# A change to a kernel

A Trainium2 kernel in raw Bass for eight cores. Each change is traced through the code before it is run; then its result is given, and at the end why.

## The inputs

From the reference program:

~~~python
kernel_name = 'mk_decoder_postln_d1_seqx_r8_7a4528'
~~~

The reference program's inputs, by name, type and shape, before any split over the cores:

~~~text
x: float32 [4, 256, 512]
ctx_4096: float32 [4, 1601, 512]
L0_attn_wq: float32 [512, 6144]
L0_attn_wkv: float32 [512, 8256]
L0_attn_wo: float32 [4096, 512]
L0_xattn_Wq: float32 [512, 512]
L0_xattn_bq: float32 [512]
L0_xattn_Wk: float32 [512, 512]
L0_xattn_bk: float32 [512]
L0_ffn_w_gate: float32 [256, 512]
L0_ffn_s_wgate: float32 [256]
L0_ffn_w_up: float32 [256, 512]
L0_ffn_s_wup: float32 [256]
L0_ffn_w_down: float32 [512, 256]
L0_ffn_s_wdown: float32 [512]
L0_ffn_inv_gate: float32 [512]
L0_ffn_inv_up: float32 [512]
L0_ffn_inv_inter: float32 [256]
~~~

## The kernel

This version passes the check below. Parts that the changes do not touch are left out, as marked.

~~~python
from contextlib import ExitStack
import concourse.bass as bass
from concourse import mybir
ALU = mybir.AluOpType
ACT = mybir.ActivationFunctionType
F32 = mybir.dt.float32
F32R = mybir.dt.float32r
BF16 = mybir.dt.bfloat16
AX_X = mybir.AxisListType.X
CORES = 8
P = 128
B, S, D = 4, 256, 512
HALVES = CORES // B
ROWS = S // HALVES
DC = D // P
H, DH = 32, 128
PAIRS = H // 2
DQ = 192
SCALE = DQ ** -0.5
NEG = -1e30
CTX = 1601
KEY_TILES = -(-CTX // P)
KEYS = KEY_TILES * P
CHUNKS = 4
TILES_OF = [KEY_TILES // CHUNKS] * (CHUNKS - 1) + [KEY_TILES - (CHUNKS - 1) * (KEY_TILES // CHUNKS)]
FIRST_TILE = [sum(TILES_OF[:j]) for j in range(CHUNKS)]
CHUNK_AT = [P * t for t in FIRST_TILE]
VALID = [P * t for t in TILES_OF[:-1]] + [CTX - CHUNK_AT[-1]]
WIDTHS = [w + w % 2 for w in VALID]
XSCALE = D ** -0.5
FI = 256
QMAX = 127.0
MAGIC = 12582912.0
LIMIT = 10.0
EPS = 1e-5
PIECE = 1024
RAW = 8
CTX_FIRST = 3
CTX_PIECES = -(-DC * sum(WIDTHS) // PIECE)
ROW_PIECES = (KEY_TILES + 1) // 2
def stream_order():
    by_turn = [[("q", 0), ("k", 0), ("v", 0)]]
    for p in range(PAIRS):
        now = [(m, p + 1) for m in "qkv"] if p + 1 < PAIRS else [("rows", j) for j in range(3)]
        now.append(("o", p))
        if CTX_FIRST <= p < CTX_FIRST + CTX_PIECES:
            now.append(("cols", p - CTX_FIRST))
        by_turn.append(now)
    last = [("xq", 0), ("xq", 1), ("xk", 0), ("xk", 1)] + [("rows", j) for j in range(3, ROW_PIECES)]
    return by_turn, last + [("ffn", j) for j in range(3)]
BY_TURN, LAST = stream_order()
ORDER = [k for now in BY_TURN for k in now] + LAST
INDEX = {k: n for n, k in enumerate(ORDER)}
def whole(k):
    return k in (("q", 0), ("xq", 0), ("xq", 1), ("xk", 0), ("xk", 1))
def high_engine(k):
    return None if whole(k) else "dve" if k[0] == "cols" else "act"
def low_engine(k):
    return None if whole(k) else "pool" if k[0] in ("o", "cols", "ffn") else "dve"
def count_on(engine_of, k):
    return sum(engine_of(j) == engine_of(k) for j in ORDER[:INDEX[k] + 1])
def width(k):
    if k == ("cols", CTX_PIECES - 1):
        return DC * sum(WIDTHS) - PIECE * (CTX_PIECES - 1)
    return D if k == ("rows", ROW_PIECES - 1) else PIECE
class Chain:
    def __init__(self, engine, semaphore):
        self.engine, self.semaphore, self.n = engine, semaphore, 0
    def step(self, ins):
        self.n += 1
        ins.then_inc(self.semaphore, 1)
    def settle(self):
        self.engine.wait_ge(self.semaphore, self.n)
def build(nc, x_cols, x_rows, mask_in, w_stream, ctx_cols, ctx_rows, xa_bq, xa_bk, ffn_rows, ident_in, out):
    ctx = ExitStack()
    with ctx:
        def sb(name, shape, dt):
            return ctx.enter_context(nc.sbuf_tensor(name, shape, dt))
        def sem(name):
            return ctx.enter_context(nc.semaphore(name))
        raw = sb("raw", [P, RAW, PIECE], F32)
        w_hi = sb("w_hi", [P, 8, PIECE], F32R)
        w_lo = sb("w_lo", [P, 8, PIECE], F32R)
        cols_w = DC * sum(WIDTHS)
        cols_hi = sb("cols_hi", [P, cols_w], F32R)
        cols_lo = sb("cols_lo", [P, cols_w], F32R)
        x_f = sb("x_f", [P, PIECE], F32)
        xt = sb("xt", [P, 2, PIECE], F32R)
        qkt = sb("qkt", [P, 2, 2, 3 * P], F32R)
        v = sb("v", [P, 2, 4 * P], F32)
# ... lines 91 to 93 left out
        at = sb("at", [P, 2, 2 * P], F32R)
        mask = sb("mask", [P, S], F32)
        ident = sb("ident", [P, P], F32)
        x_own = sb("x_own", [P, D], F32)
        x1 = sb("x1", [P, D], F32)
# ... lines 99 to 107 left out
        rinv = small[:, 8:12]
        bq = small[:, 12:16]
        bk = small[:, 16:20]
        mx = small[:, 20:24]
        cb = small[:, 24:25]
# ... lines 113 to 123 left out
        qsc = small[:, 56:68]
        x_f4 = x_f[:, :].rearrange("p (c t) -> p c t", c=DC)
        xt4 = xt[:, :, :].rearrange("p h (c t) -> p h c t", c=DC)
        x1t = pt[:, :].rearrange("p (c t) -> p c t", c=DC)
        qt = v[:, 0, :].rearrange("p (c t) -> p c t", c=DC)
        ptx = xt[:, :, :].rearrange("p s (h n) -> p s h n", h=2)
        qt8 = qp[:, :, :, :]
        raw_f = raw[:, :, :].rearrange("p s n -> p (s n)")
        inv_x = rows[:, 0:2 * D].rearrange("p (w d) -> p w d", w=2)
        inv_i = rows[:, 2 * D:2 * D + FI]
        s_first = 2 * D + FI
        s_ffn = [rows[:, a:a + w] for a, w in ((s_first, FI), (s_first + FI, FI), (s_first + 2 * FI, D))]
        xq = raw_f[:, 0:2 * D].rearrange("p (w d) -> p w d", w=2)
        silu = raw_f[:, 3 * D:3 * D + FI]
        in_xs = raw_f[:, 3 * D + FI:4 * D]
        x_bf = raw_f[:, 4 * D:4 * D + D // 2].bitcast(BF16)
        in_bf = raw_f[:, 5 * D:5 * D + FI // 2].bitcast(BF16)
        y = raw_f[:, 6 * D:7 * D]
        bank = [ctx.enter_context(nc.psum_tensor(f"bank{i}", [P, 512], F32)) for i in range(8)]
        o_bank, qk_bank, v_bank, t_bank, pv_bank = bank[0], bank[1:3], bank[3], bank[5], bank[6]
        s_bank = [bank[4], bank[7]]
        last_pv_bank = [pv_bank, v_bank]
        q_bank = [bank[7], bank[3], bank[1], bank[2]]
        x1t_bank = [bank[5], bank[6]]
        qp_bank = [bank[4], bank[6], bank[5], bank[0]]
        cb_bank = bank[3]
        xs_bank = [bank[1], bank[2], bank[5], bank[7]]
        early_bank, late_bank = bank[0], [bank[6], bank[1]]
        xp_bank = [bank[3], bank[4]]
        gate_t_bank, up_t_bank = [bank[1], bank[6]], [bank[2], bank[0]]
        gu_bank, dn_bank = [bank[4], bank[3]], [bank[7], bank[2]]
        idle_bank = bank[5]
        landed = [sem(f"landed{i}") for i in range(RAW)]
        consts_in = sem("consts_in")
        own_cols_in = sem("own_cols_in")
        other_cols_in = sem("other_cols_in")
        first_q_in = sem("first_q_in")
        ident_set = sem("ident_in")
        warm_set = sem("warm_set")
        zeros_set = sem("zeros_set")
        scale_done = sem("scale_done")
        half_set = sem("half_set")
        var_done = sem("var_done")
        rstd_done = sem("rstd_done")
        own_in = sem("own_in")
        x_hi = sem("x_hi")
        x_lo = sem("x_lo")
        ffn_rows_in = sem("ffn_rows_in")
        hi_done = {"act": sem("hi_by_act"), "dve": sem("hi_by_dve")}
        lo_done = {"dve": sem("lo_by_dve"), "pool": sem("lo_by_pool")}
        q_mm = sem("q_mm")
        q_out = sem("q_out")
        qk_mm = sem("qk_mm")
        qk_hi = sem("qk_hi")
        qk_lo = sem("qk_lo")
        v_mm = sem("v_mm")
        v_out = sem("v_out")
        s_mm = sem("s_mm")
        masked = sem("masked")
        exped = sem("exped")
        inverted = sem("inverted")
        normed = sem("normed")
# ... lines 186 to 228 left out
        stored = sem("stored")
        def source(k):
            if k[0] == "cols":
                return ctx_cols[k[1]][:, 0:width(k)]
            if k[0] == "rows":
                return ctx_rows[k[1]][:, 0:width(k)]
            if k[0] in "qkvo":
                return w_stream[4 * k[1] + "qkvo".index(k[0])]
            return w_stream[4 * PAIRS + {"xq": 0, "xk": 2, "ffn": 4}[k[0]] + k[1]]
        Q_SLOT, K_SLOT, V_SLOT, O_SLOT = 0, 2, 4, 6
        ROWS_IN = [(K_SLOT, (qk_mm, 2 * PAIRS - 2)), (V_SLOT, (v_mm, PAIRS - 1)), (Q_SLOT, (q_mm, PAIRS - 1)),
                   (K_SLOT + 1, (qk_mm, 2 * PAIRS)), (V_SLOT + 1, (v_mm, PAIRS)), (Q_SLOT + 1, (q_mm, PAIRS)),
                   (O_SLOT, (o_mm, PAIRS - 1))]
        def w_slot(k):
            return ROWS_IN[k[1]][0] if k[0] == "rows" else {"q": Q_SLOT, "k": K_SLOT, "v": V_SLOT, "o": O_SLOT}[k[0]] + k[1] % 2
        def parts(k):
            if k[0] in ("cols", "ffn"):
                a, w = PIECE * k[1], width(k)
                return cols_hi[:, a:a + w], cols_lo[:, a:a + w]
            return tuple(w[:, w_slot(k), split_cols(k)] for w in (w_hi, w_lo))
        def split_cols(k):
            return slice(D if k == ("k", 0) else 0, width(k))
        def raw_of(k):
            return raw[:, INDEX[k] % RAW, 0:width(k)]
        def free(k):
            if k[0] == "rows":
                return ROWS_IN[k[1]][1]
            if k[0] == "ffn":
                return xs_mm, CHUNKS
            if k[0] == "cols" or k[1] < 2:
                return None
            return {"q": (q_mm, k[1] - 1), "k": (qk_mm, 2 * (k[1] - 1)), "v": (v_mm, k[1] - 1), "o": (o_mm, k[1] - 1)}[k[0]]
        def raw_free(k):
            if k == ("k", 0):
                return qk_mm, 2
            if whole(k):
                return {"q": (q_mm, 1), "xq": (xq_mm, DC), "xk": (qp_mm, DC)}[k[0]]
            return low_count(k)
        def landing(k):
            n = INDEX[k]
            return landed[n % RAW], 16 * (n // RAW + 1)
        def high_count(k):
            return hi_done[high_engine(k)], count_on(high_engine, k)
        def low_count(k):
            return lo_done[low_engine(k)], count_on(low_engine, k)
        block = ctx.enter_context(nc.Block())
        @block.sync
        def _(sp):
            x_dram = x_cols.rearrange("p (c t) -> p c t", c=DC)
            sp.dma_start(x_f4[:, :, P:S], x_dram[:, :, P:S]).then_inc(own_cols_in, 16)
            half = PIECE // 2
            sp.dma_start(raw_of(ORDER[0])[:, 0:half], source(ORDER[0])[:, 0:half]).then_inc(first_q_in, 16)
            sp.dma_start(raw_of(ORDER[0])[:, half:PIECE], source(ORDER[0])[:, half:PIECE]).then_inc(landed[0], 16)
            sp.dma_start(x_f4[:, :, 0:P], x_dram[:, :, 0:P]).then_inc(other_cols_in, 16)
            for n, k in enumerate(ORDER):
                if n == 0:
                    continue
                if n == INDEX[("v", 0)]:
                    sp.dma_start(ident[:, :], ident_in).then_inc(ident_set, 16)
                if n == INDEX[("q", 1)]:
                    sp.dma_start(mask[:, :], mask_in).then_inc(consts_in, 16)
                    sp.dma_start(bq, xa_bq).then_inc(consts_in, 16)
                    sp.dma_start(bk, xa_bk).then_inc(consts_in, 16)
                if n == INDEX[("o", 0)]:
                    sp.dma_start(x_own[:, :], x_rows).then_inc(own_in, 16)
                if n == INDEX[("o", PAIRS // 2)]:
                    sp.dma_start(rows[:, :], ffn_rows).then_inc(ffn_rows_in, 16)
                if n >= RAW:
                    sp.wait_ge(*raw_free(ORDER[n - RAW]))
                sp.dma_start(raw_of(k), source(k)).then_inc(landed[n % RAW], 16)
            for j in range(2):
                half = slice(j * D // 2, (j + 1) * D // 2)
                sp.wait_ge(y_done, j + 1)
                sp.dma_start(out[:, half], y[:, half]).then_inc(stored, 16)
            sp.wait_ge(stored, 32)
        @block.gpsimd
        def _(pool):
            def low(k):
                hi, lo = parts(k)
                pool.wait_ge(*high_count(k))
                pool.tensor_tensor(lo, raw_of(k)[:, split_cols(k)], hi.bitcast(F32), ALU.subtract).then_inc(lo_done["pool"], 1)
            for now in BY_TURN:
                for k in now:
                    if low_engine(k) == "pool":
                        low(k)
            def deviation(n):
                pool.wait_ge(var_done, n)
                pool.tensor_tensor(rstd, var, minus_half, ALU.pow).then_inc(rstd_done, 1)
            pool.wait_ge(half_set, 1)
            deviation(1)
            pool.wait_ge(ffn_rows_in, 16)
            for j in range(3):
                k = ("ffn", j)
                pool.wait_ge(*landing(k))
                w = raw_of(k).rearrange("p (c d) -> p c d", c=PIECE // s_ffn[j].shape[-1])
                pool.tensor_tensor(w, w, s_ffn[j].unsqueeze(1).to_broadcast(w.shape), ALU.mult).then_inc(ffn_scaled, 1)
            low(("ffn", 0))
            low(("ffn", 1))
            deviation(2)
            pool.wait_ge(xb_cast, 1)
            pool.tensor_tensor(xq[:, 1, :], x_bf, inv_x[:, 1, :], ALU.mult).then_inc(smooth, 1)
            low(("ffn", 2))
            deviation(3)
        @block.scalar
        def _(act):
            def high(k):
                act.wait_ge(*(landing(k) if k[0] != "ffn" else (ffn_scaled, k[1] + 1)))
                if free(k):
                    act.wait_ge(*free(k))
                nc.scalar.copy(parts(k)[0], raw_of(k)[:, split_cols(k)]).then_inc(hi_done["act"], 1)
            def exp_scores(p):
                for h in range(2):
                    c = 2 * (p % 2) + h
                    act.wait_ge(masked, 2 * p + h + 1)
                    nc.scalar.activation(prob[:, h, :], s_bank[h][:, 0:S], ACT.Exp, bias=nbias[:, c:c + 1],
                                         scale=-1.0, accum_out=rsum[:, c:c + 1]).then_inc(exped, 1)
            def qk_high(p, h):
                act.wait_ge(qk_mm, 2 * p + h + 1)
                nc.scalar.copy(qkt[:, 0, h, :], qk_bank[h][:, 0:3 * P]).then_inc(qk_hi, 1)
            def q_copy(p):
                act.wait_ge(q_mm, p + 1)
                nc.scalar.copy(q_rows[:, :], v_bank[:, 0:S]).then_inc(q_out, 1)
            def v_copy(p):
                act.wait_ge(v_mm, p + 1)
                nc.scalar.copy(v[:, p % 2, :], v_bank[:, :]).then_inc(v_out, 1)
            def pt_copy(p):
                act.wait_ge(t_mm, p + 1)
                nc.scalar.copy(pt[:, :], t_bank[:, :]).then_inc(pt_out, 1)
            def at_high(p):
                act.wait_ge(pv_mm, p + 1)
                nc.scalar.copy(at[:, 0, :], pv_bank[:, 0:2 * P]).then_inc(at_hi, 1)
            def at_high_last(h):
                act.wait_ge(pv_mm, PAIRS + h)
                nc.scalar.copy(at[:, 0, h * P:(h + 1) * P], last_pv_bank[h][:, 0:P]).then_inc(at_hi, 1)
            act.wait_ge(warm_set, 1)
            nc.scalar.activation(warm[:, 1:2], warm[:, 0:1], ACT.Exp)
            act.wait_ge(own_cols_in, 16)
            act.wait_ge(other_cols_in, 16)
            nc.scalar.copy(xt[:, 0, :], x_f[:, :]).then_inc(x_hi, 1)
            high(("k", 0))
            q_copy(0)
            high(("v", 0))
            for p in range(PAIRS):
                mine = [k for k in BY_TURN[p + 1] if high_engine(k) == "act"]
                if p > 0:
                    exp_scores(p - 1)
                    q_copy(p)
                if p == 1:
                    high(("o", 0))
                if p == 0:
                    qk_high(p, 0)
                    high(mine[0])
                    qk_high(p, 1)
                    high(mine[1])
                    v_copy(p)
                    high(mine[2])
                    continue
                high(mine[0])
                high(mine[1])
                qk_high(p, 0)
                high(mine[2])
                qk_high(p, 1)
                pt_copy(p - 1)
                high(mine[3])
                if p + 1 < PAIRS:
                    v_copy(p)
                    at_high(p - 1)
                else:
                    at_high(p - 1)
                    exp_scores(p)
                    v_copy(p)
            pt_copy(PAIRS - 1)
            at_high_last(0)
            at_high_last(1)
            high(("rows", 3))
            high(("rows", 4))
            for j in range(2):
                act.wait_ge(x1t_mm, j + 1)
                nc.scalar.copy(x1t[:, 2 * j:2 * j + 2, :].rearrange("p c t -> p (c t)"), x1t_bank[j][:, 0:S])\
                    .then_inc(x1t_out, 1)
            high(("rows", 5))
            act.wait_ge(consts_in, 48)
            for c in range(DC):
                act.wait_ge(xq_mm, c + 1)
                nc.scalar.activation(qt[:, c, :], q_bank[c][:, 0:P], ACT.Identity, bias=bq[:, c:c + 1])\
                    .then_inc(xq_out, 1)
            high(("rows", 6))
            for c in range(DC):
                act.wait_ge(qp_mm, c + 1)
                nc.scalar.copy(qp[:, 0, c, :], qp_bank[c][:, 0:P]).then_inc(qp_hi, 1)
            act.wait_ge(pad_set, 1)
            def exp_context(j):
                g = j // 2
                act.wait_ge(xb_done, g + 1)
                nc.scalar.activation(xs[:, CHUNK_AT[j]:CHUNK_AT[j] + VALID[j]], xs_bank[j][:, 0:VALID[j]], ACT.Exp,
                                     bias=xbias[:, g:g + 1], scale=XSCALE,
                                     accum_out=xsums[:, j:j + 1]).then_inc(x_exp, 1)
            def xp_high(j):
                act.wait_ge(xt_mm, j + 1)
                if j >= 2:
                    act.wait_ge(xpv_mm, j - 1)
                w = TILES_OF[j] * P
                nc.scalar.copy(ptx[:, j % 2, 0, 0:w], xp_bank[j % 2][:, 0:w]).then_inc(xp_hi, 1)
            exp_context(0)
            exp_context(1)
            xp_high(0)
# ... lines 435 to 439 left out
            xp_high(2)
            high(("ffn", 0))
            xp_high(3)
            high(("ffn", 1))
            high(("ffn", 2))
            act.wait_ge(magic_set, 1)
            nc.scalar.activation(warm[:, 1:2], warm[:, 0:1], ACT.Silu)
            act.wait_ge(scale_done, 1)
            for j in range(2):
                half = xq[:, 0, j * S:(j + 1) * S]
                nc.scalar.activation(half, half, ACT.Identity, bias=magic, scale=qsc[:, 1:2]).then_inc(quant_gate, 1)
            for j in range(2):
                act.wait_ge(gate_t_mm, j + 1)
# ... lines 453 to 460 left out
        def _(dve):
            ch = Chain(dve, step)
            def high(k):
                dve.wait_ge(*landing(k))
                if free(k):
                    dve.wait_ge(*free(k))
                nc.vector.tensor_copy(parts(k)[0], raw_of(k)[:, split_cols(k)]).then_inc(hi_done["dve"], 1)
            def low(k):
                hi, lo = parts(k)
                dve.wait_ge(*high_count(k))
                nc.vector.tensor_tensor(lo, raw_of(k)[:, split_cols(k)], hi.bitcast(F32), ALU.subtract).then_inc(lo_done["dve"], 1)
            def mask_scores(p):
                for h in range(2):
                    c = 2 * (p % 2) + h
                    dve.wait_ge(s_mm, 2 * p + h + 1)
                    sc = s_bank[h][:, 0:S]
                    nc.vector.tensor_tensor_reduce(sc, sc, mask[:, :], -SCALE, 3.0e38, ALU.add, ALU.min,
                                                   nbias[:, c:c + 1]).then_inc(masked, 1)
            def normalise(p):
                for h in range(2):
                    c = 2 * (p % 2) + h
                    dve.wait_ge(exped, 2 * p + h + 1)
                    nc.vector.reciprocal(rinv[:, c:c + 1], rsum[:, c:c + 1]).then_inc(inverted, 1)
                    dve.wait_ge(inverted, 2 * p + h + 1)
                    nc.vector.tensor_scalar(prob[:, h, :], prob[:, h, :], rinv[:, c:c + 1], None, ALU.mult)\
                        .then_inc(normed, 1)
            def qk_low(p, h):
                dve.wait_ge(qk_hi, 2 * p + h + 1)
                nc.vector.tensor_tensor(qkt[:, 1, h, :], qk_bank[h][:, 0:3 * P], qkt[:, 0, h, :].bitcast(F32),
                                        ALU.subtract).then_inc(qk_lo, 1)
            def at_low(p):
                dve.wait_ge(at_hi, p + 1)
                nc.vector.tensor_tensor(at[:, 1, :], pv_bank[:, 0:2 * P], at[:, 0, :].bitcast(F32),
                                        ALU.subtract).then_inc(at_lo, 1)
            nc.vector.memset(zeros[:, :], 0.0).then_inc(zeros_set, 1)
            nc.vector.memset(warm, 0.0).then_inc(warm_set, 1)
            nc.vector.memset(minus_half, -0.5).then_inc(half_set, 1)
            nc.vector.memset(neg_magic, -MAGIC)
            nc.vector.memset(magic, MAGIC).then_inc(magic_set, 1)
            nc.vector.memset(xs[:, CTX:KEYS], 0.0).then_inc(pad_set, 1)
            dve.wait_ge(x_hi, 1)
            nc.vector.tensor_tensor(xt[:, 1, :], x_f[:, :], xt[:, 0, :].bitcast(F32), ALU.subtract).then_inc(x_lo, 1)
            low(("k", 0))
            low(("v", 0))
            dve.wait_ge(consts_in, 48)
            for p in range(PAIRS):
                mine = [k for k in BY_TURN[p + 1] if low_engine(k) == "dve"]
                if p > 1:
                    mask_scores(p - 1)
                if p > 0:
                    normalise(p - 1)
                if p == 0:
                    qk_low(p, 0)
                    low(mine[0])
                    qk_low(p, 1)
                    low(mine[1])
                    mask_scores(p)
                    low(mine[2])
                    continue
                low(mine[0])
                low(mine[1])
                qk_low(p, 0)
                low(mine[2])
                qk_low(p, 1)
                for k in BY_TURN[p + 1]:
                    if high_engine(k) == "dve":
                        high(k)
                at_low(p - 1)
            mask_scores(PAIRS - 1)
            normalise(PAIRS - 1)
            for h in range(2):
                dve.wait_ge(at_hi, PAIRS + h)
                nc.vector.tensor_tensor(at[:, 1, h * P:(h + 1) * P], last_pv_bank[h][:, 0:P],
                                        at[:, 0, h * P:(h + 1) * P].bitcast(F32), ALU.subtract).then_inc(at_lo, 1)
            norms = [0]
            def scaled(dst, src):
                return nc.vector.tensor_scalar(dst, src, mv[:, 0:1], rstd, ALU.subtract, ALU.mult)
            def part_stats(j, src):
                ch.settle()
                ch.step(nc.vector.bn_stats(stats[:, 6 * j:6 * j + 6], src))
            def moments(n_parts):
                ch.settle()
                ch.step(nc.vector.bn_aggr(mv, stats[:, 0:6 * n_parts]))
                ch.settle()
                nc.vector.tensor_scalar(var, mv[:, 1:2], EPS, None, ALU.add).then_inc(var_done, 1)
                norms[0] += 1
                dve.wait_ge(rstd_done, norms[0])
            HALF_ROW = [slice(j * D // 2, (j + 1) * D // 2) for j in range(2)]
            dve.wait_ge(o_mm, PAIRS)
            part_stats(0, o_bank[:, :])
            moments(1)
            for half in HALF_ROW:
                scaled(x1[:, half], o_bank[:, half]).then_inc(x1_done, 1)
            low(("rows", 3))
            low(("rows", 4))
            low(("rows", 5))
            low(("rows", 6))
            for c in range(DC):
                dve.wait_ge(qp_hi, c + 1)
                nc.vector.tensor_tensor(qp[:, 1, c, :], qp_bank[c][:, 0:P], qp[:, 0, c, :].bitcast(F32),
                                        ALU.subtract).then_inc(qp_lo, 1)
            dve.wait_ge(cb_mm, 1)
            ch.step(nc.vector.tensor_scalar(cb, cb_bank[:, 0:1], XSCALE, None, ALU.mult))
            def chunk_max(j):
                dve.wait_ge(xs_mm, j + 1)
                ch.step(nc.vector.reduce_max(mx[:, j:j + 1], xs_bank[j][:, 0:VALID[j]], AX_X))
            def group_bias(g):
                ch.settle()
                ch.step(nc.vector.reduce_max(gmax[:, g:g + 1], mx[:, 2 * g:2 * g + 2], AX_X))
                ch.settle()
                ch.step(nc.vector.tensor_scalar(gmax[:, g:g + 1], gmax[:, g:g + 1], XSCALE, cb, ALU.mult, ALU.add))
                ch.settle()
                nc.vector.tensor_tensor(xbias[:, g:g + 1], cb, gmax[:, g:g + 1], ALU.subtract).then_inc(xb_done, 1)
            def xp_low(j):
                dve.wait_ge(xp_hi, j + 1)
                w = TILES_OF[j] * P
                nc.vector.tensor_tensor(ptx[:, j % 2, 1, 0:w], xp_bank[j % 2][:, 0:w],
                                        ptx[:, j % 2, 0, 0:w].bitcast(F32), ALU.subtract).then_inc(xp_lo, 1)
            chunk_max(0)
            chunk_max(1)
# ... lines 581 to 589 left out
            ch.settle()
            nc.vector.tensor_scalar(gneg, gmax, xtop, None, ALU.subtract).then_inc(gneg_done, 1)
            xp_low(2)
            xp_low(3)
# ... lines 594 to 608 left out
            ch.settle()
            for j, half in enumerate(HALF_ROW):
                dve.wait_ge(xpv_mm, 5 + j)
                ch.step(nc.vector.scalar_tensor_tensor(x2[:, half], late_bank[j][:, 0:D // 2], gw[:, 1:2], x2[:, half],
                                                       ALU.mult, ALU.add))
                part_stats(j, x2[:, half])
            moments(2)
            scaled(x_bf, x2[:, :]).then_inc(xb_cast, 1)
# ... lines 617 to 619 left out
            def scale_of(x_, k):
                scale, recip, amax = qsc[:, 2 * k:2 * k + 1], qsc[:, 2 * k + 1:2 * k + 2], qsc[:, 6 + k:7 + k]
                ch.settle()
                ch.step(nc.vector.tensor_reduce(amax, x_, AX_X, ALU.max, apply_absolute_value=True))
                ch.settle()
                ch.step(nc.vector.tensor_scalar(scale, amax, 1.0 / QMAX, 1e-8, ALU.mult, ALU.max))
                ch.settle()
                return nc.vector.reciprocal(recip, scale)
            def quantise(x_, k):
                return nc.vector.tensor_scalar(x_, x_, qsc[:, 2 * k + 1:2 * k + 2], MAGIC, ALU.mult, ALU.add)
# ... lines 630 to 632 left out
            ch.settle()
            for half in HALF_ROW:
                quantise(xq[:, 1, half], 1).then_inc(quant_up, 1)
            for j in range(2):
                dve.wait_ge(up_t_mm, j + 1)
# ... lines 638 to 650 left out
            quantise(in_xs, 2).then_inc(qi_done, 1)
            for j, half in enumerate(HALF_ROW):
                dve.wait_ge(dn_mm, j + 1)
                ch.step(nc.vector.scalar_tensor_tensor(y[:, half], dn_bank[j][:, 0:D // 2], qsc[:, 4:5], x2[:, half],
                                                       ALU.mult, ALU.add))
                part_stats(j, y[:, half])
            moments(2)
            for half in HALF_ROW:
                scaled(y[:, half], y[:, half]).then_inc(y_done, 1)
        @block.tensor
        def _(pe):
            def three(out_, lhs, rhs, steps, start=True, stop=True):
                n, k = 3 * len(steps), 0
                for st in steps:
                    for a, b in ((0, 0), (0, 1), (1, 0)):
                        ins = nc.tensor.matmul(out_, lhs(a, st), rhs(b, st), start=start and k == 0,
                                               stop=stop and k == n - 1)
                        k += 1
                return ins
            def exact(out_, lhs, rhs, steps):
                for st in steps:
                    ins = nc.tensor.matmul(out_, lhs(st), rhs(st), start=st == 0, stop=st == len(steps) - 1)
                return ins
            def keep_clock(n):
                for _ in range(n):
                    nc.tensor.matmul(idle_bank[:, :], zeros[:, 0:P], zeros[:, :], start=True, stop=True)
            w_parts = (w_hi, w_lo)
            def q_project(p):
                if p == 0:
                    w = raw_of(("q", 0))
                    pe.wait_ge(own_cols_in, 16)
                    for c in range(DC):
                        if c % 2 == 0:
                            pe.wait_ge(*((first_q_in, 16) if c == 0 else landing(("q", 0))))
                        ins = nc.tensor.matmul(v_bank[:, 0:S], x_f4[:, c, P:2 * P], w[:, c * S:(c + 1) * S],
                                               start=c == 0, stop=c == DC - 1)
                    ins.then_inc(q_mm, 1)
                else:
                    slot = w_slot(("q", p))
                    pe.wait_ge(*low_count(("q", p)))
                    pe.wait_ge(v_out, p)
                    three(v_bank[:, 0:S], lambda a, c: xt4[:, a, c, P:2 * P],
                          lambda b, c: w_parts[b][:, slot, c * S:(c + 1) * S], range(DC)).then_inc(q_mm, 1)
            def k_project(p, h):
                slot = w_slot(("k", p))
                if p > 0:
                    pe.wait_ge(qk_lo, 2 * (p - 1) + h + 1)
                if p == 0 and h == 0:
                    pe.wait_ge(*landing(("k", 0)))
                    pe.wait_ge(other_cols_in, 16)
                    w = raw_of(("k", 0))
                    exact(qk_bank[0][:, P:3 * P], lambda c: w[:, c * P:(c + 1) * P], lambda c: x_f4[:, c, :], range(DC))
                    pe.wait_ge(ident_set, 16)
                else:
                    pe.wait_ge(*low_count(("k", p)))
                    if p == 0:
                        pe.wait_ge(x_lo, 1)
                    three(qk_bank[h][:, P:3 * P], lambda a, c: w_parts[a][:, slot, h * D + c * P:h * D + (c + 1) * P],
                          lambda b, c: xt4[:, b, c, :], range(DC))
                if h == 0:
                    pe.wait_ge(q_out, p + 1)
                nc.tensor.transpose(qk_bank[h][:, 0:P], q_rows[:, h * P:(h + 1) * P], ident[:, :]).then_inc(qk_mm, 1)
            def v_project(p, r):
                slot = w_slot(("v", p))
                if r == 0:
                    pe.wait_ge(*low_count(("v", p)))
                    if p > 0:
                        pe.wait_ge(v_out, p)
                ins = three(v_bank[:, r * S:(r + 1) * S], lambda a, c: xt4[:, a, c, r * P:(r + 1) * P],
                            lambda b, c: w_parts[b][:, slot, c * S:(c + 1) * S], range(DC))
                if r == 1:
                    ins.then_inc(v_mm, 1)
            def scores(p):
                for h in range(2):
                    pe.wait_ge(qk_lo, 2 * p + h + 1)
                    if p > 0:
                        pe.wait_ge(exped, 2 * (p - 1) + h + 1)
                    three(s_bank[h][:, 0:S], lambda a, _: qkt[:, a, h, 0:P], lambda b, _: qkt[:, b, h, P:3 * P],
                          [0]).then_inc(s_mm, 1)
            def transpose_p(p):
                if p > 0:
                    pe.wait_ge(pt_out, p)
                for h in range(2):
                    pe.wait_ge(normed, 2 * p + h + 1)
                    for r in range(2):
                        ins = nc.tensor.transpose(t_bank[:, (2 * h + r) * P:(2 * h + r + 1) * P],
                                                  prob[:, h, r * P:(r + 1) * P], ident[:, :])
                ins.then_inc(t_mm, 1)
            def attend_head(p, h, out_):
                return exact(out_, lambda r: v[:, p % 2, r * S + h * P:r * S + (h + 1) * P],
                             lambda r: pt[:, (2 * h + r) * P:(2 * h + r + 1) * P], range(2))
            def attend(p):
                pe.wait_ge(v_out, p + 1)
                pe.wait_ge(pt_out, p + 1)
                if p > 0:
                    pe.wait_ge(at_lo, p)
                for h in range(2):
                    ins = attend_head(p, h, pv_bank[:, h * P:(h + 1) * P])
                ins.then_inc(pv_mm, 1)
            def output_head(p, h, stop=False):
                slot = w_slot(("o", p))
                if h == 0:
                    pe.wait_ge(*low_count(("o", p)))
                    pe.wait_ge(at_lo, p + 1)
                return three(o_bank[:, :], lambda a, _: at[:, a, h * P:(h + 1) * P],
                             lambda b, _: w_parts[b][:, slot, h * D:(h + 1) * D], [0], start=False, stop=stop)
            def output(p):
                output_head(p, 0)
                output_head(p, 1).then_inc(o_mm, 1)
            def output_last():
                slot = w_slot(("o", PAIRS - 1))
                pe.wait_ge(*low_count(("o", PAIRS - 1)))
                for h in range(2):
                    for part, (a, b) in enumerate(((0, 0), (0, 1), (1, 0))):
                        if part != 1:
                            pe.wait_ge((at_hi, at_lo)[a], PAIRS + h)
                        ins = nc.tensor.matmul(o_bank[:, :], at[:, a, h * P:(h + 1) * P],
                                               w_parts[b][:, slot, h * D:(h + 1) * D], start=False,
                                               stop=h == 1 and part == 2)
                ins.then_inc(o_mm, 1)
            pe.wait_ge(zeros_set, 1)
            keep_clock(8)
            for p in range(PAIRS):
                q_project(p)
                if p == 2:
                    pe.wait_ge(own_in, 16)
                    nc.tensor.matmul(o_bank[:, :], ident[:, :], x_own[:, :], start=True, stop=False)
                if p > 1:
                    output(p - 2)
# ... lines 780 to 799 left out
            output_last()
            keep_clock(8)
            for j in range(2):
                pe.wait_ge(x1_done, j + 1)
                for i in range(2):
                    c = 2 * j + i
                    ins = nc.tensor.transpose(x1t_bank[j][:, i * P:(i + 1) * P], x1[:, c * P:(c + 1) * P], ident[:, :])
                ins.then_inc(x1t_mm, 1)
            def by_halves(banks, name, operand, ready, done):
                for j in range(2):
                    pe.wait_ge(*ready(j))
                    for c in range(DC):
                        for k in (2 * j, 2 * j + 1):
                            a = (k % 2) * D + c * P
                            ins = nc.tensor.matmul(banks[c][:, 0:P], raw_of((name, j))[:, a:a + P], operand[:, k, :],
                                                   start=k == 0, stop=k == DC - 1)
                        if j == 1:
                            ins.then_inc(done, 1)
            for j in range(2):
                pe.wait_ge(*landing(("xq", j)))
            by_halves(q_bank, "xq", x1t, lambda j: (x1t_out, j + 1), xq_mm)
            for j in range(2):
                pe.wait_ge(*landing(("xk", j)))
            by_halves(qp_bank, "xk", qt, lambda j: (xq_out, 2 * j + 2), qp_mm)
            exact(cb_bank[:, 0:1], lambda k: qt[:, k, :], lambda k: bk[:, k:k + 1], range(DC)).then_inc(cb_mm, 1)
            def context_scores(j):
                base = DC * CHUNK_AT[j]
                pe.wait_ge(*low_count(("cols", (base + DC * WIDTHS[j] - 1) // PIECE)))
                for k in range(DC):
                    if j == 0:
                        pe.wait_ge(qp_lo, k + 1)
                    ins = three(xs_bank[j][:, 0:WIDTHS[j]], lambda a, _: qp[:, a, k, :],
                                lambda b, _: (cols_hi, cols_lo)[b][:, base + k * WIDTHS[j]:
                                                                   base + (k + 1) * WIDTHS[j]],
                                [0], start=k == 0, stop=k == DC - 1)
                ins.then_inc(xs_mm, 1)
            def transpose_context(j):
                pe.wait_ge(x_exp, j + 1)
                if j >= 2:
                    pe.wait_ge(xp_lo, j - 1)
                for i in range(TILES_OF[j]):
                    ins = nc.tensor.transpose(xp_bank[j % 2][:, i * P:(i + 1) * P],
                                              xs[:, (FIRST_TILE[j] + i) * P:(FIRST_TILE[j] + i + 1) * P], ident[:, :])
                ins.then_inc(xt_mm, 1)
            def attend_context(j, out_, cols):
                pe.wait_ge(xp_lo, j + 1)
                for i in range(TILES_OF[j]):
                    tile = FIRST_TILE[j] + i
                    k = ("rows", tile // 2)
                    pe.wait_ge(*low_count(k))
                    at_ = (tile % 2) * D + cols.start
                    ins = three(out_, lambda a, _: ptx[:, j % 2, a, i * P:(i + 1) * P],
                                lambda b, _: w_parts[b][:, w_slot(k), at_:at_ + cols.stop - cols.start], [0],
                                start=j % 2 == 0 and i == 0, stop=j % 2 == 1 and i == TILES_OF[j] - 1)
                ins.then_inc(xpv_mm, 1)
# ... lines 855 to 859 left out
            transpose_context(1)
            attend_context(0, early_bank[:, :], slice(0, D))
            transpose_context(2)
            attend_context(1, early_bank[:, :], slice(0, D))
            transpose_context(3)
            for j in (2, 3):
                for half in range(2):
                    attend_context(j, late_bank[half][:, 0:D // 2], slice(half * D // 2, (half + 1) * D // 2))
            keep_clock(23)
            pe.wait_ge(*low_count(("ffn", 1)))
            def transpose_quantised(w, j, ready, banks, done):
                pe.wait_ge(ready, j + 1)
                for i in range(2):
                    c = 2 * j + i
                    ins = nc.tensor.transpose(banks[j][:, i * P:(i + 1) * P], xq[:, w, c * P:(c + 1) * P], ident[:, :])
                ins.then_inc(done, 1)
            def project_quantised(w, j, ready):
                pe.wait_ge(ready, j + 1)
                for c in (2 * j, 2 * j + 1):
                    for part in range(2):
                        a = w * PIECE + c * FI
                        ins = nc.tensor.matmul(gu_bank[w][:, 0:FI], qt8[:, w, c, :],
                                               (cols_hi, cols_lo)[part][:, a:a + FI],
                                               start=c == 0 and part == 0, stop=c == DC - 1 and part == 1)
                if j == 1:
                    ins.then_inc(gu_mm, 1)
# ... lines 886 to 891 left out
            for j in range(2):
                project_quantised(1, j, up_out)
            keep_clock(10)
            pe.wait_ge(*low_count(("ffn", 2)))
            pe.wait_ge(qi_done, 1)
            for c in range(2):
                ins = nc.tensor.transpose(t_bank[:, c * P:(c + 1) * P], in_xs[:, c * P:(c + 1) * P], ident[:, :])
            ins.then_inc(qi_mm, 1)
            pe.wait_ge(qi_out, 1)
            for j in range(2):
                for c in range(2):
                    for part in range(2):
                        a = 2 * PIECE + c * D + j * D // 2
                        ins = nc.tensor.matmul(dn_bank[j][:, 0:D // 2], qit[:, c, :],
                                               (cols_hi, cols_lo)[part][:, a:a + D // 2],
                                               start=c == 0 and part == 0, stop=c == 1 and part == 1)
                ins.then_inc(dn_mm, 1)
_ARGS = ["x_cols", "x_rows", "mask_in", "w_stream", "ctx_cols", "ctx_rows", "xa_bq", "xa_bk", "ffn_rows", "ident_in"]
def kernel(x, ctx_4096, L0_attn_wq, L0_attn_wkv, L0_attn_wo, L0_xattn_Wq, L0_xattn_bq, L0_xattn_Wk, L0_xattn_bk,
# ... lines 911 to 915 left out
    def tiles(a):
        a = np.asarray(a)
        return np.ascontiguousarray(a.reshape(-1, P, a.shape[-1]).transpose(1, 0, 2)).reshape(P, -1)
# ... lines 919 to 922 left out
    wo = np.asarray(L0_attn_wo).reshape(PAIRS, 2 * DH, D)
    w_stream = np.empty((4 * PAIRS + 7, P, PIECE), np.float32)
    for p in range(PAIRS):
        w_stream[4 * p] = tiles(wq[:, 2 * p:2 * p + 2].reshape(D, 2 * DH))
        w_stream[4 * p + 1] = np.concatenate([tiles(wk[:, 2 * p + h]) for h in range(2)], 1)
        w_stream[4 * p + 2] = tiles(wv[:, p])
        w_stream[4 * p + 3] = tiles(wo[p])
    w_stream[4 * PAIRS:4 * PAIRS + 2] = tiles(np.asarray(L0_xattn_Wq).T).reshape(P, 2, PIECE).transpose(1, 0, 2)
    w_stream[4 * PAIRS + 2:4 * PAIRS + 4] = tiles(L0_xattn_Wk).reshape(P, 2, PIECE).transpose(1, 0, 2)
    for n, w in enumerate((L0_ffn_w_gate, L0_ffn_w_up, L0_ffn_w_down)):
# ... lines 933 to 945 left out
        b, half = divmod(core, HALVES)
        own = x_all[b, half * ROWS:(half + 1) * ROWS]
        other = x_all[b, (1 - half) * ROWS:(2 - half) * ROWS]
        mask = np.zeros((P, S), np.float32)
        mask[:, :P] = 0.0 if half else NEG
        mask[:, P:][~np.tri(P, dtype=bool)] = NEG
        cols = np.zeros((P, CTX_PIECES * PIECE), np.float32)
# ... lines 953 to 956 left out
        cols = cols.reshape(P, CTX_PIECES, PIECE).transpose(1, 0, 2)
# ... lines 958 to 961 left out
            "x_cols": tiles(np.concatenate([other, own]).T),
# ... lines 963 to 969 left out
    args = [nc.dram_tensor(n, in_maps[0][n].shape, mybir.dt.from_np(in_maps[0][n].dtype), kind="ExternalInput").ap()
            for n in _ARGS]
    out = nc.dram_tensor("out", [P, D], F32, kind="ExternalOutput").ap()
# ... lines 973 to 976 left out
~~~

## The check

Each version is built for the chip and then run in the instruction-level simulator with its race detector on. The run must end, and the outputs must be finite and agree with the reference within bounds. A version can fail by a data race, a semaphore race, a deadlock, NaN or inf, wrong values, a read of memory that it has not written, or a refusal by the build. The simulator fills memory that was never written with NaN and refuses most reads of bytes that still belong to an earlier tile.

## Change 1, to the kernel above

~~~diff
--- before.py
+++ after.py
@@ -155,9 +155,11 @@
         idle_bank = bank[5]
         landed = [sem(f"landed{i}") for i in range(RAW)]
         consts_in = sem("consts_in")
-        own_cols_in = sem("own_cols_in")
-        other_cols_in = sem("other_cols_in")
+        mask_here = sem("mask_here")
+        x_front_in = sem("x_front_in")
+        x_back_in = sem("x_back_in")
         first_q_in = sem("first_q_in")
+        first_k_in = sem("first_k_in")
         ident_set = sem("ident_in")
         warm_set = sem("warm_set")
         zeros_set = sem("zeros_set")
@@ -274,25 +276,23 @@
         block = ctx.enter_context(nc.Block())
         @block.sync
         def _(sp):
-            x_dram = x_cols.rearrange("p (c t) -> p c t", c=DC)
-            sp.dma_start(x_f4[:, :, P:S], x_dram[:, :, P:S]).then_inc(own_cols_in, 16)
             half = PIECE // 2
-            sp.dma_start(raw_of(ORDER[0])[:, 0:half], source(ORDER[0])[:, 0:half]).then_inc(first_q_in, 16)
-            sp.dma_start(raw_of(ORDER[0])[:, half:PIECE], source(ORDER[0])[:, half:PIECE]).then_inc(landed[0], 16)
-            sp.dma_start(x_f4[:, :, 0:P], x_dram[:, :, 0:P]).then_inc(other_cols_in, 16)
+            k_raw, k_dram = raw_of(("k", 0)), source(("k", 0))
+            sp.dma_start(x_f[:, 0:half], x_cols[:, 0:half]).then_inc(x_front_in, 16)
+            sp.dma_start(x_f[:, half:PIECE], x_cols[:, half:PIECE]).then_inc(x_back_in, 16)
+            sp.dma_start(k_raw[:, 0:half], k_dram[:, 0:half]).then_inc(first_k_in, 16)
+            sp.dma_start(k_raw[:, half:PIECE], k_dram[:, half:PIECE]).then_inc(landed[INDEX[("k", 0)]], 16)
             for n, k in enumerate(ORDER):
-                if n == 0:
+                if n <= INDEX[("k", 0)]:
                     continue
-                if n == INDEX[("v", 0)]:
-                    sp.dma_start(ident[:, :], ident_in).then_inc(ident_set, 16)
                 if n == INDEX[("q", 1)]:
-                    sp.dma_start(mask[:, :], mask_in).then_inc(consts_in, 16)
-                    sp.dma_start(bq, xa_bq).then_inc(consts_in, 16)
-                    sp.dma_start(bk, xa_bk).then_inc(consts_in, 16)
+                    sp.dma_start(mask[:, :], mask_in).then_inc(mask_here, 16)
                 if n == INDEX[("o", 0)]:
                     sp.dma_start(x_own[:, :], x_rows).then_inc(own_in, 16)
                 if n == INDEX[("o", PAIRS // 2)]:
                     sp.dma_start(rows[:, :], ffn_rows).then_inc(ffn_rows_in, 16)
+                    sp.dma_start(bq, xa_bq).then_inc(consts_in, 16)
+                    sp.dma_start(bk, xa_bk).then_inc(consts_in, 16)
                 if n >= RAW:
                     sp.wait_ge(*raw_free(ORDER[n - RAW]))
                 sp.dma_start(raw_of(k), source(k)).then_inc(landed[n % RAW], 16)
@@ -360,11 +360,17 @@
             def at_high_last(h):
                 act.wait_ge(pv_mm, PAIRS + h)
                 nc.scalar.copy(at[:, 0, h * P:(h + 1) * P], last_pv_bank[h][:, 0:P]).then_inc(at_hi, 1)
+            half = PIECE // 2
+            q_raw, q_dram = raw_of(("q", 0)), source(("q", 0))
+            act.dma_start(q_raw[:, 0:half], q_dram[:, 0:half]).then_inc(first_q_in, 16)
+            act.dma_start(q_raw[:, half:PIECE], q_dram[:, half:PIECE]).then_inc(landed[INDEX[("q", 0)]], 16)
+            act.dma_start(ident[:, :], ident_in).then_inc(ident_set, 16)
             act.wait_ge(warm_set, 1)
             nc.scalar.activation(warm[:, 1:2], warm[:, 0:1], ACT.Exp)
-            act.wait_ge(own_cols_in, 16)
-            act.wait_ge(other_cols_in, 16)
-            nc.scalar.copy(xt[:, 0, :], x_f[:, :]).then_inc(x_hi, 1)
+            act.wait_ge(x_front_in, 16)
+            nc.scalar.copy(xt[:, 0, 0:half], x_f[:, 0:half]).then_inc(x_hi, 1)
+            act.wait_ge(x_back_in, 16)
+            nc.scalar.copy(xt[:, 0, half:PIECE], x_f[:, half:PIECE]).then_inc(x_hi, 1)
             high(("k", 0))
             q_copy(0)
             high(("v", 0))
@@ -373,8 +379,6 @@
                 if p > 0:
                     exp_scores(p - 1)
                     q_copy(p)
-                if p == 1:
-                    high(("o", 0))
                 if p == 0:
                     qk_high(p, 0)
                     high(mine[0])
@@ -389,6 +393,8 @@
                 high(mine[2])
                 qk_high(p, 1)
                 pt_copy(p - 1)
+                if p == 1:
+                    high(("o", 0))
                 high(mine[3])
                 if p + 1 < PAIRS:
                     v_copy(p)
@@ -407,7 +413,7 @@
                 nc.scalar.copy(x1t[:, 2 * j:2 * j + 2, :].rearrange("p c t -> p (c t)"), x1t_bank[j][:, 0:S])\
                     .then_inc(x1t_out, 1)
             high(("rows", 5))
-            act.wait_ge(consts_in, 48)
+            act.wait_ge(consts_in, 32)
             for c in range(DC):
                 act.wait_ge(xq_mm, c + 1)
                 nc.scalar.activation(qt[:, c, :], q_bank[c][:, 0:P], ACT.Identity, bias=bq[:, c:c + 1])\
@@ -498,11 +504,14 @@
             nc.vector.memset(neg_magic, -MAGIC)
             nc.vector.memset(magic, MAGIC).then_inc(magic_set, 1)
             nc.vector.memset(xs[:, CTX:KEYS], 0.0).then_inc(pad_set, 1)
-            dve.wait_ge(x_hi, 1)
-            nc.vector.tensor_tensor(xt[:, 1, :], x_f[:, :], xt[:, 0, :].bitcast(F32), ALU.subtract).then_inc(x_lo, 1)
+            half = PIECE // 2
+            for j, cols in enumerate((slice(0, half), slice(half, PIECE))):
+                dve.wait_ge(x_hi, j + 1)
+                nc.vector.tensor_tensor(xt[:, 1, cols], x_f[:, cols], xt[:, 0, cols].bitcast(F32),
+                                        ALU.subtract).then_inc(x_lo, 1)
             low(("k", 0))
             low(("v", 0))
-            dve.wait_ge(consts_in, 48)
+            dve.wait_ge(mask_here, 16)
             for p in range(PAIRS):
                 mine = [k for k in BY_TURN[p + 1] if low_engine(k) == "dve"]
                 if p > 1:
@@ -678,13 +687,18 @@
             def q_project(p):
                 if p == 0:
                     w = raw_of(("q", 0))
-                    pe.wait_ge(own_cols_in, 16)
                     for c in range(DC):
-                        if c % 2 == 0:
-                            pe.wait_ge(*((first_q_in, 16) if c == 0 else landing(("q", 0))))
+                        if c == 0:
+                            pe.wait_ge(x_front_in, 16)
+                            pe.wait_ge(first_q_in, 16)
+                        if c == 2:
+                            keep_clock(2)
+                            pe.wait_ge(x_back_in, 16)
+                            pe.wait_ge(*landing(("q", 0)))
                         ins = nc.tensor.matmul(v_bank[:, 0:S], x_f4[:, c, P:2 * P], w[:, c * S:(c + 1) * S],
                                                start=c == 0, stop=c == DC - 1)
                     ins.then_inc(q_mm, 1)
+                    keep_clock(2)
                 else:
                     slot = w_slot(("q", p))
                     pe.wait_ge(*low_count(("q", p)))
@@ -696,15 +710,14 @@
                 if p > 0:
                     pe.wait_ge(qk_lo, 2 * (p - 1) + h + 1)
                 if p == 0 and h == 0:
-                    pe.wait_ge(*landing(("k", 0)))
-                    pe.wait_ge(other_cols_in, 16)
+                    pe.wait_ge(first_k_in, 16)
                     w = raw_of(("k", 0))
                     exact(qk_bank[0][:, P:3 * P], lambda c: w[:, c * P:(c + 1) * P], lambda c: x_f4[:, c, :], range(DC))
                     pe.wait_ge(ident_set, 16)
                 else:
                     pe.wait_ge(*low_count(("k", p)))
                     if p == 0:
-                        pe.wait_ge(x_lo, 1)
+                        pe.wait_ge(x_lo, 2)
                     three(qk_bank[h][:, P:3 * P], lambda a, c: w_parts[a][:, slot, h * D + c * P:h * D + (c + 1) * P],
                           lambda b, c: xt4[:, b, c, :], range(DC))
                 if h == 0:
~~~

### Trace

1. The diff, hunk by hunk.
 - Semaphores: `own_cols_in` and `other_cols_in` go; `mask_here`, `x_front_in`, `x_back_in` and `first_k_in` arrive.
 - SP: `x_f` arrives as two contiguous halves and raw slot 1 (`("k", 0)`) as two halves. The q and ident loads leave SP. The loop starts at n = 2. `bq`/`bk` move to `("o", 8)`, and the mask gets its own semaphore.
 - ACT start: it issues the two q halves and ident, then copies `xt[:, 0]` in two halves with two `x_hi` increments.
 - ACT turn 1: `high(("o", 0))` moves from before `high(mine[0])` to after `pt_copy(p - 1)`.
 - ACT later: `consts_in` 32 instead of 48.
 - DVE: two `x_lo` steps, then a wait on `mask_here`.
 - PE: new waits in `q_project(0)`, two `keep_clock(2)`, `first_k_in` in `k_project(0, 0)`, and `x_lo` 2.

2. x halves. `half` is 512. `x_f4` is (c t) with t = 256, so columns 0:512 hold c = 0, 1 and 512:1024 hold c = 2, 3. PE waits `x_front_in` 16 before c = 0 and `x_back_in` 16 before c = 2. `k_project(0, 0)` reads all four c, later on the same PE queue, after both waits. Both token halves of each c come with these loads, so the lost `other_cols_in` wait is covered.

3. Raw slot 0. ACT loads q in halves: `first_q_in` for columns 0:512 and `landed[0]` for the rest. With S = 256, c = 0, 1 read 0:512 after `first_q_in`, and c = 2, 3 read 512:1024 after `landed[0]` 16. Does SP's later use of `landed[0]` mix with this? ORDER is q0, k0, v0, q1, k1, v1, o0, q2, k2, v2, o1, so n = 8 is k2 in slot 0. SP first waits `raw_free(("q", 0))` = `q_mm` 1, which PE posts after its wait on `landed[0]`. The second increment of 16 is ordered behind that wait. SP and ACT are both HWDGE issuers, so a plain load from ACT is legal.

4. Raw slot 1. `exact` for head 0 reads `w[:, c*P:(c+1)*P]`, columns 0:512, and `first_k_in` covers exactly these. Who waits for columns 512:1024? `high(("k", 0))` waits `landing`, `landed[1]` 16, and `split_cols` gives 512:1024. DVE's low follows it, and PE's head 1 follows the low. Slot 1 is refilled at n = 9 after `qk_mm` 2, later than all of these.

5. xt. ACT increments `x_hi` at 1 and 2; DVE waits j + 1 for the matching columns and posts `x_lo` 1 and 2. PE waits `x_lo` 2 before its first read of `xt4`. The counts agree.

6. ident, mask, bq, bk. PE waits `ident_set` 16 before its first ident transpose. DVE waits `mask_here` 16 before `mask_scores(0)`. ACT waits `consts_in` 32 = 2 × 16 before using `bq`. PE reads `bk` after `xq_out` 4, which ACT posts after that wait.

7. `keep_clock(2)` inside the open q group: it writes `idle_bank` = bank 5 while the group sits in `v_bank` = bank 3. The Trainium skill's PSUM page says that `first_mm` clears only the bank it writes, so the partial sum survives. `t_bank` is also bank 5, but its transposes come later on the same engine and bank 5 holds nothing yet.

8. The moved `high(("o", 0))`. Consumers do not wait for a named weight; they wait for `high_count(k)`, which is `count_on(high_engine, k)`: the number of "act" entries in ORDER up to k. q0 is whole, so the ACT counts are k0 = 1, v0 = 2, q1 = 3, k1 = 4, v1 = 5, o0 = 6, q2 = 7, k2 = 8, v2 = 9, o1 = 10. Does ACT still issue in this order?
 - Before the loop: k0, v0, giving 1, 2.
 - p = 0: `mine` is BY_TURN[1] = q1, k1, v1, o0; it runs `mine[0..2]`, giving 3, 4, 5, then `continue`.
 - p = 1, old code: o0 gives 6, then q2, k2, v2, o1 give 7 to 10. This matches.
 - p = 1, new code: `high(mine[0])` = q2 gives 6, k2 gives 7, v2 gives 8; after `qk_high(1, 1)` and `pt_copy(0)`, o0 gives 9; then o1 gives 10.
 The order no longer matches for four entries; it agrees again from 10 on.

9. Who waits at those values? Pool's first piece is `low(("o", 0))`: `pool.wait_ge(*high_count(k))` = `hi_by_act` ≥ 6. Value 6 is now posted by q2's copy. Pool then runs `tensor_tensor(lo, raw_of(k)..., hi.bitcast(F32), subtract)` with hi = `w_hi[:, 6, :]` (O_SLOT 6 + 0) and raw slot 6. ACT writes `w_hi[:, 6, :]` only at increment 9, after two more highs, two `qk_high` and `pt_copy(0)`. Nothing orders Pool's read against that write. The slot has no earlier writer either: `free(("o", 0))` is None, the first use of the slot.

10. The raw side of the same read. Pool has no landing wait of its own in `low`. It relied on ACT's wait for `landed[6]` inside o0's high. Before value 6, ACT waited only on the landings of k0, v0, q1, k1, v1 and q2 (slots 1, 2, 3, 4, 5, 7). SP issues o0 (n = 6) before q2 (n = 7). So Pool's read of raw slot 6 no longer stands behind a wait on `landed[6]` itself.

11. The DVE side. `low(q2)` waits 7 (k2 done) and `low(k2)` waits 8 (v2 done): late but safe. `low(v2)` waits 9, which is o0's copy, behind `pt_copy(0)` needing `t_mm` 1. `qk_low(1, 1)` stands behind `low(v2)` on DVE. If PE ran `scores(1)` before `transpose_p(0)`, a cycle would close; that PE order is in the left-out lines 780 to 799, so no deadlock can be concluded. Pool's premature read happens on release by q2's copy, ahead of that point.

12. Consequence for slot 6 of raw: Pool's `lo_by_pool` 1 also lets SP refill raw slot 6 at n = 14 (`raw_free` = `low_count(("o", 0))`) without ACT's high of o0 having read it. That is a second unordered pair.

13. Weighing. The handshakes of the split loads close. The moved call breaks the match between issue order and ORDER-based counts: Pool reads `w_hi` slot 6 with no order against ACT's write. That is present on every schedule. The same read would also take bytes never written, which could show as NaN or an unwritten read, but the missing order is the root and what a race detector reports. A deadlock is only possible, on unprinted lines. The forecast is a data race.

Verdict before the run: it fails with a data race (chance of passing: 3 in 100).

### Result

The version read memory that it had not written, or went out of bounds.

~~~text
RuntimeError: Attempt to read data for sbuf tensor w_hi (id: 7) accessed memory that's uninitialized
~~~

## Trying a fix

Steps 8 and 9 found it: the message's uninitialized `w_hi` is slot 6, read by Pool at `hi_by_act` 6, now posted by q2. `high(("o", 0))` must again be ACT's sixth counted copy. Restoring its place mends Pool's and DVE's waits and the raw refill together.

~~~diff
--- before.py
+++ after.py
@@ -380,4 +380,6 @@
                     exp_scores(p - 1)
                     q_copy(p)
+                if p == 1:
+                    high(("o", 0))
                 if p == 0:
                     qk_high(p, 0)
@@ -394,6 +396,4 @@
                 qk_high(p, 1)
                 pt_copy(p - 1)
-                if p == 1:
-                    high(("o", 0))
                 high(mine[3])
                 if p + 1 < PAIRS:
~~~

ACT again posts o0 as 6 and q2, k2, v2, o1 as 7 to 10, as `count_on` expects, so Pool waits for both the landing and the copy. The patch adds no new wait. The split loads remain, with `landed[0]` raised from ACT and later SP, ordered through `q_mm`, and the counts 32, 16 and 2 agree. A hidden fault in left-out lines is the remaining risk, and a small one. Chance of passing: 93 in 100.

The patched version passed the check.

The pass confirms that the unwritten read goes once o0's copy again posts 6, and that the split loads pass beside it; it does not show how a chip behaves, as the patched version was not run on one. The patch cures the fault and adds no wait. It gives up the later place of `high(("o", 0))` in turn 1. A semaphore of o0's own would be another place to mend: o0's copy would raise it, `high_count` would return it, and `count_on` would leave o0 out of the "act" counts of the later pieces. That version was not run.

## Why change 1 failed

A counting wait names a total, not a piece, so a piece's copy must post no later than the value that its consumer awaits. `count_on` and `high_count` take that value from ORDER, and issuing the counted copies in ORDER's sequence meets the rule for every piece. Before the change, o0's copy stood ahead of `high(mine[0])` and posted 6 itself, after its wait on `landed[6]`. A chip would be harmed: Pool would subtract stale bytes and PE would use that `w_lo` in the output projection (not run).

The trace in hindsight. Steps 8 and 9 reached the cause with correct counts. Step 13 went wrong: "the missing order is the root and what a race detector reports". It assumed, without checking, that the race report comes before the refusal of the read. Step 9 had already noted that slot 6 "has no earlier writer either", and the check names a read of memory never written as a failure of its own.

The unordered raw slot 6 accesses of step 12 are a further consequence, with no run reporting them; the patched version does not have them, since 6 is posted by o0's own copy. The possible cycle of step 11 also goes, because v2's own copy then posts 9.

To carry over. When a producer call is moved among calls that share one counting semaphore, recount which call posts each awaited value. If the early consumer reads a slot on its first use, expect an unwritten read rather than only a race.
